# A change to a kernel

A Trainium2 kernel in raw Bass. Each change is traced through the code before it is run; then its result is given, and at the end why.

## The inputs

From the reference program:

~~~python
kernel_name = 'mk_vit_tower_cls_d4_tok_img1024_r4_e944b1'
~~~

The reference program's inputs, by name, type and shape:

~~~text
x: float32 [8, 256, 256, 1]
cls_tok: float32 [1, 1, 256]
L0_tok_Wa: float32 [1024, 1]
L0_tok_ba: float32 [1]
L0_tok_Wd1: float32 [3072, 3]
L0_tok_bd1: float32 [3]
L0_tok_Wd2: float32 [12288, 3]
L0_tok_bd2: float32 [3]
L0_tok_Wd3: float32 [49152, 3]
L0_tok_bd3: float32 [3]
L0_attn_Wk: float32 [64, 256]
L0_attn_Wv: float32 [64, 256]
L0_attn_Wq: float32 [64, 256]
L0_attn_Wg: float32 [1, 256]
L0_attn_bg: float32 [1]
L0_attn_Wo: float32 [256, 64]
L0_ffn_norm_scale: float32 [256]
L0_ffn_w_router: float32 [8, 256]
L0_ffn_w_up: float32 [8, 1024, 256]
L0_ffn_w_down: float32 [8, 256, 512]
L1_attn_Wq_down: float32 [256, 1024]
L1_attn_Wk_down: float32 [256, 1024]
L1_attn_Wv_down: float32 [256, 1024]
L1_attn_Wq_up_c: float32 [64, 8]
L1_attn_Wq_up_e: float32 [64, 8]
L1_attn_Wk_up_c: float32 [64, 8]
L1_attn_Wk_up_e: float32 [64, 8]
L1_attn_Wv_up: float32 [64, 16]
L1_attn_Wc: float32 [256, 256]
L1_ffn_w_router: float32 [16, 256]
L1_ffn_gate_up_proj: float32 [16, 256, 1024]
L1_ffn_down_proj: float32 [16, 512, 256]
L1_ffn_w_gate: float32 [512, 256]
L1_ffn_w_up: float32 [512, 256]
L1_ffn_w_down: float32 [256, 512]
L2_attn_Win_f: float32 [1024, 256]
L2_attn_convw_f: float32 [512, 4]
L2_attn_convb_f: float32 [512]
L2_attn_Wx_f: float32 [80, 512]
L2_attn_Wdt_f: float32 [512, 16]
L2_attn_bdt_f: float32 [512]
L2_attn_Alog_f: float32 [512, 32]
L2_attn_Dp_f: float32 [512]
L2_attn_Wout_f: float32 [256, 512]
L2_attn_ln_g_f: float32 [256]
L2_attn_ln_b_f: float32 [256]
L2_attn_Win_b: float32 [1024, 256]
L2_attn_convw_b: float32 [512, 4]
L2_attn_convb_b: float32 [512]
L2_attn_Wx_b: float32 [80, 512]
L2_attn_Wdt_b: float32 [512, 16]
L2_attn_bdt_b: float32 [512]
L2_attn_Alog_b: float32 [512, 32]
L2_attn_Dp_b: float32 [512]
L2_attn_Wout_b: float32 [256, 512]
L2_attn_ln_g_b: float32 [256]
L2_attn_ln_b_b: float32 [256]
L2_attn_Wfuse: float32 [256, 512]
L2_attn_bfuse: float32 [256]
L2_ffn_gate_w: float32 [8, 256]
L2_ffn_down_w: float32 [8, 64, 256]
L2_ffn_down_b: float32 [8, 64]
L2_ffn_up_w: float32 [8, 256, 64]
L2_ffn_up_b: float32 [8, 256]
L3_attn_W_Q: float32 [256, 256]
L3_attn_W_K: float32 [256, 256]
L3_attn_W_V: float32 [256, 256]
L3_attn_W_K_prime: float32 [256, 256]
L3_attn_W_O: float32 [256, 256]
L3_attn_alpha: float32 []
L3_ffn_router_w: float32 [32, 256]
L3_ffn_router_b: float32 [32]
L3_ffn_weights1: float32 [32, 256, 64]
L3_ffn_bias1: float32 [32, 64]
L3_ffn_weights2: float32 [32, 64, 256]
L3_ffn_bias2: float32 [32, 256]
~~~

## The kernel

This version passes the check below. Parts that the changes do not touch are left out, as marked.

~~~python
from contextlib import ExitStack
import numpy as np
import concourse.bass as bass
from concourse import mybir
F32 = mybir.dt.float32
BF16 = mybir.dt.bfloat16
U32 = mybir.dt.uint32
ALU = mybir.AluOpType
ACT = mybir.ActivationFunctionType
AX = mybir.AxisListType.X
P = 128
B = 8
D = 256
C = D // P
IMG = 256
T = IMG + 1
TP = 3 * P
BANK = 512
NEG = -1.0e30
class Turn:
    def __init__(self, i, per, credit=0):
        self.i, self.per, self.credit = i, per, credit
    def __call__(self, n):
        return self.i * self.per + (n + self.credit)
def signal(nc, ctx, name):
    return ctx.enter_context(nc.semaphore(name))
class Link:
    def __init__(self, eng, sem):
        self.eng, self.sem, self.i, self.per, self.k, self.done = eng, sem, None, 0, 0, 0
    def __call__(self, ins):
        ins.then_inc(self.sem, 1)
        self.k += 1
        at = self.done + self.k
        self.eng.wait_ge(self.sem, at if self.i is None else self.i * self.per + at)
    def enter(self, i, per):
        self.done, self.k, self.i, self.per = self.done + self.k, 0, i, per
    def leave(self, rounds):
        assert self.k == self.per, (self.k, self.per)
        self.done, self.k, self.i = self.done + rounds * self.per, 0, None
def settle(eng, k):
    eng.sem_inc(k.passed, 1)
def clear(nc, k, sems):
    with nc.Block() as block:
        @block.vector
        def _(dve):
            for sem in [*sems, *k.shared]:
                dve.sem_clear(sem)
# ... lines 48 to 52 left out
        def _(sp):
            sp.dma_start(k.cls[:], cls_tok).then_inc(k.loads, 16)
            sp.wait_ge(k.loads, 16)
        @block.vector
        def _(dve):
            nc.vector.memset(k.ones[:], 1.0)
            nc.vector.memset(k.mean[:], 1.0 / D)
            nc.vector.memset(k.eps[:, 0:1], 1e-5)
            nc.vector.memset(k.eps[:, 1:2], 1e-6)
            nc.vector.memset(k.xb[:], 0.0)
            nc.vector.memset(k.ident[:], 0.0).then_inc(k.const_set, 1)
        @block.gpsimd
        def _(pool):
            pool.wait_ge(k.const_set, 1)
            nc.gpsimd.affine_select(out=k.ident[:], in_=k.ident[:], compare_op=ALU.not_equal, fill=1.0,
                                    base=0, pattern=[[-1, P]], channel_multiplier=1).then_inc(k.const_set, 1)
            pool.wait_ge(k.const_set, 2)
def section_tokens(nc, k, img, wa, wd, tok_b):
    rows = [IMG >> l for l in range(4)]
    cols = [8 >> l for l in range(4)]
    BB = 2
    G = 32
    with ExitStack() as ctx:
        sb = lambda name, shape: ctx.enter_context(nc.sbuf_tensor("tok_" + name, shape, F32))
# ... lines 77 to 91 left out
        sums = ctx.enter_context(nc.psum_tensor("tok_sums", [P, BANK], F32))
        back = nc.dram_tensor("tok_back", [B, D, IMG], F32).ap()
# ... lines 94 to 97 left out
        with nc.Block() as block:
# ... lines 99 to 114 left out
            def _(pe):
                pe.wait_ge(dots, 1)
                nc.tensor.matmul(sums[:, 0:20], group[:], part[:], start=True, stop=True).then_inc(summed, 1)
            @block.scalar
            def _(act):
                act.wait_ge(logits, 1)
                nc.scalar.activation(ex[:], lg[:], ACT.Exp).then_inc(exped, 1)
            @block.vector
            def _(dve):
# ... lines 124 to 133 left out
                for l in (1, 2, 3):
                    R, N = cols[l], rows[l]
# ... lines 136 to 163 left out
                ins.then_inc(dots, 1)
                dve.wait_ge(summed, 1)
                nc.vector.tensor_tensor(lg[:, 0:18].rearrange("p (l b s) -> p l b s", b=BB, s=3),
                                        sums[:, 0:18].rearrange("p (l b s) -> p l b s", b=BB, s=3),
# ... lines 168 to 172 left out
                link(nc.vector.tensor_reduce(mx[:], lg3, AX, ALU.max))
                nc.vector.tensor_tensor(lg3, lg3, mx[:].unsqueeze(2).broadcast_to([P, 6, 3]), ALU.subtract).then_inc(logits, 1)
                dve.wait_ge(exped, 1)
                nc.vector.tensor_scalar(ex[:, 18:20], ex[:, 18:20], 1.0, None, ALU.add)
# ... lines 177 to 188 left out
                for l in (3, 2, 1):
                    R, N = cols[l], rows[l]
# ... lines 191 to 209 left out
def layer_norm(nc, k, block, after=None):
    sq, rstd, ps = [k.ln_sq, k.ln_cen], k.ln_rstd, k.ln_ps
    def tensor(pe):
        def mean(i):
            if i:
                pe.wait_ge(k.ln_cent, i)
            for c in range(C):
                ins = nc.tensor.matmul(ps[:, 0, 0:T], k.mean[:], k.h[:, c, i:i + 1, :], start=(c == 0), stop=(c == C - 1))
            ins.then_inc(k.ln_mean, 1)
        def variance(i):
            pe.wait_ge(k.ln_sqd, i + 1)
            if i:
                pe.wait_ge(k.ln_log, i)
            for c in range(C):
                ins = nc.tensor.matmul(ps[:, 1, 0:T], k.mean[:], sq[i % 2][:, c, :], start=(c == 0), stop=(c == C - 1))
            ins.then_inc(k.ln_var, 1)
# ... lines 226 to 232 left out
        def square(i):
            act.wait_ge(k.ln_cent, i + 1)
            if i >= 2:
                act.wait_ge(k.ln_var, i - 1)
            nc.scalar.activation(sq[i % 2][:], k.x[:, :, i, :], ACT.Square).then_inc(k.ln_sqd, 1)
        def root(i):
            act.wait_ge(k.ln_var, i + 1)
            if i:
                act.wait_ge(k.ln_free, i + 1)
            nc.scalar.activation(rstd[:], ps[:, 1, 0:T], ACT.Ln, bias=k.eps[:, 0:1]).then_inc(k.ln_log, 1)
            act.wait_ge(k.ln_log, i + 1)
            nc.scalar.activation(rstd[:], rstd[:], ACT.Exp, scale=-0.5).then_inc(k.ln_std, 1)
# ... lines 245 to 249 left out
    def vector(dve):
        def center(i):
            dve.wait_ge(k.ln_mean, i + 1)
            nc.vector.tensor_tensor(k.x[:, :, i, :], k.h[:, :, i, :], ps[:, 0, 0:T].unsqueeze(1).broadcast_to([P, C, T]), ALU.subtract).then_inc(k.ln_cent, 1)
        def normalize(i):
            dve.wait_ge(k.ln_std, i + 1)
            nc.vector.tensor_tensor(k.x[:, :, i, :], k.x[:, :, i, :], rstd[:].unsqueeze(1).broadcast_to([P, C, T]), ALU.mult).then_inc(k.ln_free, 1)
        dve.sem_inc(k.ln_free, 1)
        center(0)
# ... lines 259 to 263 left out
def section_memory(nc, k, wqv, wk, wg, bg, wo):
    M = 64
    SC = 1.0 / (M ** 0.5) / (T ** 0.5)
    with ExitStack() as ctx:
        sb = lambda name, shape: ctx.enter_context(nc.sbuf_tensor("mem_" + name, shape, F32))
        ps = lambda name, shape: ctx.enter_context(nc.psum_tensor("mem_" + name, shape, F32))
# ... lines 270 to 286 left out
        with nc.Block() as block:
            @block.sync
            def _(sp):
                for dst, src in ((w_qv[:], wqv), (w_k[:], wk), (w_g[:], wg), (w_o[:], wo), (nbg[:], bg.partition_broadcast(P))):
                    sp.dma_start(dst, src).then_inc(s["w_in"], 16)
            @block.gpsimd
            def _(pool):
                nc.gpsimd.memset(mask[:], SC).then_inc(s["mask_set"], 1)
                pool.wait_ge(s["mask_set"], 1)
                nc.gpsimd.affine_select(out=mask[:], in_=mask[:], compare_op=ALU.is_ge, fill=0.0, base=0,
                                        pattern=[[1, T]], channel_multiplier=-1).then_inc(s["mask_set"], 1)
                with pool.Fori(0, B) as i:
                    pool.wait_ge(k.ln_free, i + 2)
                    pool.wait_ge(s["keys_out"], i + 1)
                    nc.gpsimd.tensor_copy(k.xb[:, :, 0:T], k.x[:, :, bass.ds(i, 1), :].rearrange("p c o t -> p c (o t)")).then_inc(s["x_in"], 1)
            @block.tensor
            def _(pe):
# ... lines 304 to 307 left out
                with pe.Fori(0, B) as i:
# ... lines 309 to 322 left out
                    nc.tensor.matmul(p_s1[:, 0:T - P], v_t[:, P:2 * P], q_t[:, P:T], start=True, stop=True)
                    nc.tensor.matmul(p_s1[0:1, 256:257], v_t[:, 2 * P:T], q_t[:, 2 * P:T], start=True, stop=True).then_inc(s["scored"], 1)
                    pe.wait_ge(s["weighed"], i + 1)
                    pe.wait_ge(s["keys_out"], i + 2)
                    nc.tensor.matmul(p_r[0:M, 0:T], keys[:, 0, :], wei[:, 0, :], start=True, stop=False)
                    nc.tensor.matmul(p_r[0:M, 0:T], keys[:, 1, :], wei[:, 1, :], start=False, stop=False)
                    nc.tensor.matmul(p_r[0:M, 0:T], keys[0:1, 2, :], wei[0:1, 2, :], start=False, stop=True).then_inc(s["readed"], 1)
                    pe.wait_ge(s["reads_out"], i + 1)
                    for c in range(C):
# ... lines 332 to 390 left out
TL = TP - P + 32
def section_attention(nc, k, tag, causal, scale, con, w_q, w_k, w_v, w_o, fold=None, rope=None, w_k2=None, alpha=None):
    A = 2 if w_k2 is not None else 1
    NQ = 2 + (A - 1)
    with ExitStack() as ctx:
        sb = lambda name, shape, dt=F32: ctx.enter_context(nc.sbuf_tensor(tag + "_" + name, shape, dt))
        ps = lambda name, shape: ctx.enter_context(nc.psum_tensor(tag + "_" + name, shape, F32))
        NR = 2 if rope else 1
# ... lines 399 to 420 left out
        NEGI, SH, SEL, MQ, MK = 0, 1, 3, 4, 5
# ... lines 422 to 424 left out
        NU = G * NQ + 2
        NS = HEADS * A
        NT = NU + 2 * NS
        NX = G * A + G + G * A
# ... lines 429 to 432 left out
        with nc.Block() as block:
# ... lines 434 to 453 left out
            def _(pool):
                pool.wait_ge(k.ln_free, B + 1)
                with pool.Fori(0, B) as i:
                    pool.wait_ge(s["x_free"], i + 1)
                    nc.gpsimd.tensor_copy(k.xb[:, :, 0:T], k.x[:, :, bass.ds(i, 1), :].rearrange("p c o t -> p c (o t)"))
                    nc.gpsimd.tensor_copy(xl[:], k.x[:, :, bass.ds(i, 1), T - 1:T].rearrange("p c o t -> p c (o t)").broadcast_to([P, C, P])).then_inc(s["x_in"], 1)
            @block.tensor
            def _(pe):
# ... lines 462 to 549 left out
                    def denominators(n):
                        pe.wait_ge(s["o_free"], o_free(n + 1))
                        pe.wait_ge(s["og_done"], og_done(n))
                        ins = nc.tensor.matmul(k.ln_ps[:, 0, 0:T], cst[:, SEL, :], os_[:, n % 2, :], start=True, stop=True)
                        ins.then_inc(s["r_done"], 1)
# ... lines 555 to 614 left out
                    def out_copy(m):
                        act.wait_ge(s["o_done"], o_done(m + 1))
                        act.wait_ge(s["og_done"], og_done(m - 1)) if m else None
                        nc.scalar.copy(os_[:, m % 2, :], po[:, 0:T]).then_inc(s["o_free"], 1)
# ... lines 619 to 740 left out
def DVE_LINKS(rope, A):
    return (G * 2 if rope else 0) + G * A + (G if A == 2 else 0)
def route_images(nc, k, s, r, E, w_r, top, p_l, p_t, gates, order):
    mx, ix, fx, hot, g, e = r["mx"], r["ix"], r["fx"], r["hot"], r["g"], r["e"]
    def pool_body(pool, i):
        if order is not None:
            pool.wait_ge(order, i + 2)
        pool.wait_ge(s["xb_free"], i + 1)
        nc.gpsimd.tensor_copy(k.xb[:, :, 0:T], k.x[:, :, bass.ds(i, 1), :].rearrange("p c o t -> p c (o t)")).then_inc(s["x_in"], 1)
    def tensor_body(pe, i):
        pe.wait_ge(s["x_in"], i + 1)
        pe.wait_ge(s["l_free"], i + 1)
        for t in range(3):
            for c in range(C):
                ins = nc.tensor.matmul(p_l[:, t * E:t * E + E], k.xb[:, c, t * P:t * P + P], w_r[:, c, :], start=(c == 0), stop=(c == C - 1))
        ins.then_inc(s["logits"], 1)
        pe.wait_ge(s["gated"], i + 1)
        pe.wait_ge(s["t_free"], i + 1)
        for t in range(3):
            ins = nc.tensor.transpose(p_t[0:E, t * P:t * P + P], g[:, t, :], k.ident[:])
        ins.then_inc(s["turned"], 1)
    def scalar_body(act, i):
        if top != "one":
            act.wait_ge(s["e_in"], i + 1)
            nc.scalar.activation(e[:], e[:], ACT.Exp).then_inc(s["e_out"], 1)
        act.wait_ge(s["turned"], i + 1)
        nc.scalar.copy(gates[0:E, bass.ds(i, 1), :].rearrange("e o t -> e (o t)"), p_t[0:E, 0:T]).then_inc(s["t_free"], 1)
    def vector_body(dve, link, i):
# ... lines 769 to 798 left out
        if top == "sigmoid1":
            nc.vector.tensor_tensor(g[:], hot[:, 0], mx[:, :, 0:1].broadcast_to([P, 3, E]), ALU.mult).then_inc(s["gated"], 1)
            return
        link(nc.vector.tensor_tensor(mx[:, :, 1:2], e[:], mx[:, :, 0:1], ALU.mult))
# ... lines 803 to 807 left out
ROUTE_SIGS = "x_in xb_free l_free logits gated t_free turned e_in e_out".split()
def route_tiles(sb, E):
    r = {n: sb(n, sh) for n, sh in (("lg", [P, 3, E]), ("mx", [P, 3, 8]), ("fx", [P, 3, 2]), ("hot", [P, 2, 3, E]),
                                    ("g", [P, 3, E]), ("e", [P, 3, 1]), ("iota", [P, E]), ("rb", [P, E]))}
    r["ix"] = sb("ix", [P, 3, 8], U32)
    return r
def section_moe(nc, k, tag, E, top, w_router, w_up, w_down, iota, scale=None, shared=False):
    HID = 512
    J = HID // P
    NE = E + (1 if shared else 0)
    rms = top == "softmax2"
    with ExitStack() as ctx:
        sb = lambda name, shape, dt=F32: ctx.enter_context(nc.sbuf_tensor(tag + "_" + name, shape, dt))
        ps = lambda name, shape: ctx.enter_context(nc.psum_tensor(tag + "_" + name, shape, F32))
# ... lines 822 to 838 left out
        g_dram = nc.dram_tensor(tag + "_gates_dram", [NE, B * T], F32).ap()
# ... lines 840 to 846 left out
        with nc.Block() as block:
            @block.sync
            def _(sp):
# ... lines 850 to 853 left out
                def load(e, u, win):
                    sp.dma_start(up[:, u], w_up[e] if isinstance(e, int) else w_up[bass.ds(e, 1)].rearrange("o p c f -> p (o c) f")).then_inc(win, 16)
                    sp.dma_start(down[:, u], w_down[e] if isinstance(e, int) else w_down[bass.ds(e, 1)].rearrange("o p c f -> p (o c) f")).then_inc(win, 16)
# ... lines 857 to 859 left out
                def load_e(e, u, win):
                    load(e, u, win)
                    row = g_dram[e] if isinstance(e, int) else g_dram[bass.ds(e, 1)].rearrange("o n -> (o n)")
                    sp.dma_start(gb[:, u].rearrange("p b t -> p (b t)"), row.partition_broadcast(P)).then_inc(win, 16)
                for u in range(2):
                    load_e(u, u, s["w_in%d" % u])
                NP = (NE - 2) // 2
# ... lines 867 to 882 left out
                def feed(n, q, v, u):
                    pool.wait_ge(s["d_done"], 2 * n + 1)
                    for o in range(2):
                        xo = k.x[:, :, bass.ds(q * 2 + o, 1), :].rearrange("p c o t -> p c (o t)")
                        go = gb[:, u, bass.ds(q * 2 + o, 1), :].broadcast_to([P, C, T])
                        ins = nc.gpsimd.tensor_tensor(xs[:, v, o], xo, go, ALU.mult)
                    ins.then_inc(s["xs_in"], 1)
# ... lines 890 to 928 left out
                def down_half(n, j, u):
                    for o in range(2):
                        pe.wait_ge(s["h_done"], n * (2 * J) + 2 * j + o + 3)
                        if j == 0:
                            pe.wait_ge(s["d_free"], 2 * n + o + 1)
                        for c in range(C):
                            ins = nc.tensor.matmul(p_d[o][:, c, 0:T], down[:, u, j, c * P:c * P + P], hid[:, o, j % 2, :],
                                                   start=(j == 0), stop=(j == J - 1))
                        if j == J - 1:
                            ins.then_inc(s["d_done"], 1)
# ... lines 939 to 1025 left out
DI, NS_, RK, KC = 512, 32, 16, 4
DJ = DI // P
NQ_ = 8
QN = NS_ // NQ_
TU = T + KC - 1
def section_mamba(nc, k, con, dirs, bfuse):
    with ExitStack() as ctx:
        sb = lambda name, shape, dt=F32: ctx.enter_context(nc.sbuf_tensor("ssm_" + name, shape, dt))
        ps = lambda name, shape: ctx.enter_context(nc.psum_tensor("ssm_" + name, shape, F32))
        w_in, w_x = sb("win", [P, C, 2 * DI]), sb("wx", [P, DJ, 2 * NS_ + RK])
        w_dt = sb("wdt", [2 * NS_ + RK, DI])
        w_out, w_fu = sb("wout", [P, DJ, D]), sb("wfu", [P, C, D])
        cols = sb("cols", [P, DJ, KC + 3])
        a_n = sb("an", [P, DJ, NS_])
        lnc = sb("lnc", [P, 3, C])
        eye3 = sb("eye3", [3 * NS_, NS_])
        sel = sb("sel", [3 * NS_, NS_, P], BF16)
        u_in = sb("uin", [P, DJ, TU])
        uc2, zs2, dt2, dtu2 = (sb(n, [P, 2, DJ, T]) for n in ("uc", "zs", "dt", "dtu"))
        bc_r = sb("bcr", [2 * NS_, T])
        part = sb("part", [2 * NS_, 3, T], BF16)
        bst2, cst2 = sb("bst", [3 * NS_, 2, T], BF16), sb("cst", [3 * NS_, 2, T], BF16)
        rank = sb("rank", [2 * NS_ + RK, T])
        cb = sb("cb", [P, NS_, T])
        da = sb("da", [P, 2, NQ_, T])
        hs = sb("hs", [P, 2, NQ_, T])
        hc = sb("hc", [P, 2, NQ_, T])
        e1, e2 = sb("e1", [P, DJ, T]), sb("e2", [P, DJ, T])
        pb = ps("pb", [P, 4, BANK])
        py = ps("py", [P, 2, BANK])
        pm = k.ln_ps
        names = ("w_in sel_set rates x_in x_free proj_done proj_free conv_done uc_done xd_done xd_out parts stacked dt_done "
                 "dt_free dt_exp dt_set c_done c_free b_done b_free da_done b_set hc_done y_free ys_done o_done o_out "
                 "t_done cent sqd var std normed f_done f_out head_link tail_link main_link act_head act_tail").split()
        s = {n: signal(nc, ctx, "ssm_" + n) for n in names}
        ln_tensor, ln_scalar, ln_vector = layer_norm(nc, k, None)
        NCH = DJ * QN
        def images(eng, body):
            body(0, 0, False, True)
            with eng.Fori(0, (B - 2) // 2) as m:
                body(2 * m + 1, 1, True, True)
                body(2 * m + 2, 0, True, True)
            body(B - 1, 1, True, False)
        def per_image(eng, sem, i, per):
            n = [0]
            def link(ins):
                n[0] += 1
                assert n[0] <= per
                ins.then_inc(sem, 1)
                eng.wait_ge(sem, i * per + n[0])
            return link
        for d, w in enumerate(dirs):
            n_w = 9 + (d == 0)
            with nc.Block() as block:
                @block.sync
                def _(sp):
                    for dst, src in ((w_in[:], w["win"]), (w_x[:], w["wx"]), (w_dt[2 * NS_:], w["wdt"]), (w_out[:], w["wout"]),
                                     (w_fu[:], w["wfu"]), (cols[:], w["cols"]), (a_n[:], w["alog"]), (lnc[:, 0:2], w["ln"]),
                                     (lnc[:, 2], bfuse)):
                        sp.dma_start(dst, src).then_inc(s["w_in"], 16)
                    if d == 0:
                        sp.dma_start(eye3[:], con["sel"]).then_inc(s["w_in"], 16)
                @block.gpsimd
                def _(pool):
                    if d == 0:
                        pool.wait_ge(k.ln_free, B + 1)
                    pool.sem_inc(s["hc_done"], 2)
                    def take(i):
                        dst = k.xb[:, :, 0:T] if d == 0 else k.xb[:, :, T - 1::-1]
                        nc.gpsimd.tensor_copy(dst, k.x[:, :, bass.ds(i, 1), :].rearrange("p c o t -> p c (o t)")).then_inc(s["x_in"], 1)
                    def body(i, v, before, after):
                        scanned, summed, c_free = Turn(i, 4 * NCH, 2), Turn(i, NCH, 2), Turn(i, NS_, 2)
                        for n in range(NCH):
                            j, q = n // QN, n % QN
                            if n == 2 and after:
                                pool.wait_ge(s["x_free"], i + 1)
                                settle(pool, k)
                                take(i + 1)
                            if j == 0:
                                pool.wait_ge(s["c_free"], c_free(NQ_ * (q + 1)))
                            pool.wait_ge(s["b_free"], scanned(4 * n + 4))
                            pool.wait_ge(s["y_free"], summed(n - 1))
                            nc.gpsimd.tensor_tensor(hc[:, n % 2], hs[:, n % 2], cb[:, q * NQ_:(q + 1) * NQ_, :], ALU.mult).then_inc(s["hc_done"], 1)
                    take(0)
                    images(pool, body)
                @block.tensor
                def _(pe):
                    if d == 0:
                        ln_tensor(pe)
                        pe.wait_ge(s["sel_set"], 1)
                    pe.wait_ge(s["w_in"], 16 * n_w)
                    def project(i, lo_, hi_):
                        pf = Turn(i, 8, 2)
                        for n in range(lo_, hi_):
                            pe.wait_ge(s["proj_free"], pf(n - 1))
                            for c in range(C):
                                ins = nc.tensor.matmul(pm[:, n % 2, 0:T], w_in[:, c, n * P:n * P + P], k.xb[:, c, 0:T], start=(c == 0), stop=(c == C - 1))
                            ins.then_inc(s["proj_done"], 1)
                    def b_c_rank(i, v):
                        pe.wait_ge(s["proj_free"], Turn(i, 8, 2)(8))
                        pe.wait_ge(s["uc_done"], i + 1)
                        for j in range(DJ):
                            ins = nc.tensor.matmul(pm[0:2 * NS_ + RK, 0, 0:T], w_x[:, j, :], uc2[:, v, j, :], start=(j == 0), stop=(j == DJ - 1))
                        ins.then_inc(s["xd_done"], 1)
                    def time_step(i):
                        pe.wait_ge(s["xd_out"], i + 1)
                        pe.wait_ge(s["parts"], 3 * i + 2)
                        r = slice(2 * NS_, 2 * NS_ + RK)
                        df = Turn(i, DJ, 2)
                        for j in range(DJ):
                            pe.wait_ge(s["dt_free"], df(j - 1))
                            nc.tensor.matmul(pm[:, j % 2, 0:T], w_dt[r, j * P:j * P + P], rank[r, :], start=True, stop=True).then_inc(s["dt_done"], 1)
                    def spread_c(i, v, q):
                        cf = Turn(i, NS_, 2)
                        if q == 0:
                            pe.wait_ge(s["dt_free"], Turn(i, DJ, 2)(DJ))
                        for n in range(NQ_ * q, NQ_ * q + NQ_):
                            pe.wait_ge(s["c_free"], cf(n - 1))
                            nc.tensor.matmul(pm[:, n % 2, 0:T], sel[:, n, :], cst2[:, v, :], start=True, stop=True).then_inc(s["c_done"], 1)
                    def spread_b(i, v, n):
                        bf_ = Turn(i, 4 * NCH, 2)
                        for m in range(4):
                            pe.wait_ge(s["b_free"], bf_(4 * n + m - 1))
                            for o in range(2):
                                st = (n % QN) * NQ_ + 2 * m + o
                                ins = nc.tensor.matmul(pb[:, 2 * (m % 2) + o, 0:T], sel[:, st, :], bst2[:, v, :], start=True, stop=True)
                            ins.then_inc(s["b_done"], 1)
                    def total(i, n):
                        j, q = n // QN, n % QN
                        pe.wait_ge(s["hc_done"], Turn(i, NCH, 2)(n + 1))
                        if q == 0:
                            pe.wait_ge(s["ys_done"], Turn(i, DJ, 2)(j - 1))
                        for m in range(NQ_):
                            ins = nc.tensor.matmul(py[:, j % 2, 0:T], k.ident[:], hc[:, n % 2, m, :], start=(q == 0 and m == 0), stop=(q == QN - 1 and m == NQ_ - 1))
                        ins.then_inc(s["y_free"], 1)
                    def tail(i, v, step):
                        if step == 0:
                            pe.wait_ge(s["ys_done"], Turn(i, DJ, 2)(DJ))
                            for c in range(C):
# ... lines 1165 to 1183 left out
                    def body(i, v, before, after):
                        pe.wait_ge(s["stacked"], i + 1)
                        for n in range(NCH):
                            spread_b(i, v, n)
                            if n < QN:
                                spread_c(i, v, n)
                            if before and n in (4, 5, 6, 8):
                                if n == 4:
                                    pe.wait_ge(s["c_free"], Turn(i, NS_, 2)(NS_))
                                tail(i - 1, 1 - v, {4: 0, 5: 1, 6: 2, 8: 3}[n])
                            if after:
                                if n == 9:
                                    if before:
                                        pe.wait_ge(s["f_out"], i)
                                    else:
                                        pe.wait_ge(s["c_free"], Turn(i, NS_, 2)(NS_))
                                    pe.wait_ge(s["x_in"], i + 2)
                                    project(i + 1, 0, 4)
                                if n == 11:
                                    project(i + 1, 4, 8)
                                if n == 12:
                                    b_c_rank(i + 1, 1 - v)
                                if n == 13:
                                    time_step(i + 1)
                            if n >= 2:
                                total(i, n - 2)
                        total(i, NCH - 2)
                        total(i, NCH - 1)
                    pe.wait_ge(s["x_in"], 1)
                    project(0, 0, 8)
                    b_c_rank(0, 0)
                    time_step(0)
                    images(pe, body)
                    pe.wait_ge(s["c_free"], Turn(B - 1, NS_, 2)(NS_))
                    for step in range(4):
                        tail(B - 1, 1, step)
                @block.scalar
                def _(act):
# ... lines 1222 to 1228 left out
                    act.sem_inc(s["proj_free"], 2)
                    act.sem_inc(s["c_free"], 2)
                    def take_u(i):
                        for n in range(DJ):
                            act.wait_ge(s["proj_done"], Turn(i, 8)(n + 1))
                            nc.scalar.copy(u_in[:, n, KC - 1:TU], pm[:, n % 2, 0:T]).then_inc(s["proj_free"], 1)
                    def take_z(i, v):
                        for n in range(DJ):
                            act.wait_ge(s["proj_done"], Turn(i, 8)(DJ + n + 1))
                            nc.scalar.activation(zs2[:, v, n, :], pm[:, n % 2, 0:T], ACT.Silu).then_inc(s["proj_free"], 1)
                        act.wait_ge(s["conv_done"], i + 1)
                        nc.scalar.activation(uc2[:, v], e1[:], ACT.Silu).then_inc(s["uc_done"], 1)
                        act.preload_act_table_set("natural_log_exp_and_others")
                    def stack(i, v):
                        act.wait_ge(s["xd_done"], i + 1)
                        r = slice(2 * NS_, 2 * NS_ + RK)
                        nc.scalar.copy(rank[r, :], pm[r, 0, 0:T]).then_inc(s["xd_out"], 1)
                        act.wait_ge(s["parts"], 3 * i + 3)
                        for m in range(3):
                            nc.scalar.copy(bst2[NS_ * m:NS_ * m + NS_, v, :], part[0:NS_, m, :])
                            ins = nc.scalar.copy(cst2[NS_ * m:NS_ * m + NS_, v, :], part[NS_:2 * NS_, m, :])
                        ins.then_inc(s["stacked"], 1)
                    def soften(i, v):
                        hlink = per_image(act, s["act_head"], i, 2)
                        act.wait_ge(s["dt_free"], Turn(i, DJ, 2)(DJ))
                        hlink(nc.scalar.activation(e1[:], dt2[:, v], ACT.Abs))
                        hlink(nc.scalar.activation(e1[:], e1[:], ACT.Exp, scale=-1.0))
                        nc.scalar.activation(e2[:], e1[:], ACT.Ln, bias=k.ones[:, 0:1]).then_inc(s["dt_exp"], 1)
                    def tail(i, step):
                        if step == 0:
                            act.wait_ge(s["o_done"], i + 1)
                            nc.scalar.copy(k.ln_sq[:], pm[:, :, 0:T]).then_inc(s["o_out"], 1)
                        if step == 1:
                            act.wait_ge(s["cent"], i + 1)
                            nc.scalar.activation(k.ln_sq[:], k.ln_cen[:], ACT.Square).then_inc(s["sqd"], 1)
                        if step == 2:
                            act.wait_ge(s["var"], i + 1)
                            per_image(act, s["act_tail"], i, 1)(nc.scalar.activation(k.ln_rstd[:], pm[:, 1, 0:T], ACT.Ln, bias=k.eps[:, 0:1]))
                            nc.scalar.activation(k.ln_rstd[:], k.ln_rstd[:], ACT.Exp, scale=-0.5).then_inc(s["std"], 1)
                    def body(i, v, before, after):
                        act.wait_ge(s["dt_set"], i + 1)
                        for n in range(NCH):
                            j, q = n // QN, n % QN
                            if before or n:
                                act.wait_ge(s["b_free"], Turn(i, 4 * NCH, 2)(4 * n - 4))
                            for m in range(NQ_):
                                st = q * NQ_ + m
                                ins = nc.scalar.activation(da[:, n % 2, m, 1:T], dt2[:, v, j, 1:T], ACT.Exp, scale=a_n[:, j, st:st + 1])
                            ins.then_inc(s["da_done"], 1)
                            if n < QN:
                                for m in range(NQ_ * n, NQ_ * n + NQ_):
                                    act.wait_ge(s["c_done"], Turn(i, NS_)(m + 1))
                                    nc.scalar.copy(cb[:, m, :], pm[:, m % 2, 0:T]).then_inc(s["c_free"], 1)
                            if before and n in (4, 6, 7):
                                tail(i - 1, {4: 0, 6: 1, 7: 2}[n])
                            if after:
                                if n == 9:
                                    take_u(i + 1)
                                if n == 11:
                                    take_z(i + 1, 1 - v)
                                if n == 12:
                                    stack(i + 1, 1 - v)
                                if n == 13:
                                    soften(i + 1, 1 - v)
# ... lines 1293 to 1299 left out
                @block.vector
                def _(dve):
                    if d == 0:
                        ln_vector(dve)
                        dve.wait_ge(k.ln_free, B + 1)
                    link = Link(dve, k.dve_link)
                    link(nc.vector.memset(u_in[:, :, 0:KC - 1], 0.0))
                    link(nc.vector.memset(da[:, :, :, 0:1], 0.0))
                    dve.wait_ge(s["w_in"], 16 * n_w)
                    if d == 0:
                        nc.vector.tensor_copy(sel[:], eye3[:].unsqueeze(2).broadcast_to([3 * NS_, NS_, P])).then_inc(s["sel_set"], 1)
                    nc.vector.tensor_scalar_min(a_n[:], a_n[:], 83.0).then_inc(s["rates"], 1)
                    dve.sem_inc(s["b_free"], 2)
                    dve.sem_inc(s["y_free"], 2)
                    dve.sem_inc(s["ys_done"], 2)
                    dve.sem_inc(s["dt_free"], 2)
                    def conv(i, hlink):
                        dve.wait_ge(s["proj_free"], Turn(i, 8, 2)(DJ))
                        for j in range(DJ):
                            ins = nc.vector.tensor_scalar(e1[:, j, :], u_in[:, j, 0:T], cols[:, j, 0:1], cols[:, j, KC:KC + 1], ALU.mult, ALU.add)
                        hlink(ins)
                        for m in range(1, KC):
                            for j in range(DJ):
                                ins = nc.vector.scalar_tensor_tensor(out=e1[:, j, :], in0=u_in[:, j, m:m + T], scalar=cols[:, j, m:m + 1], in1=e1[:, j, :], op0=ALU.mult, op1=ALU.add)
                            if m < KC - 1:
                                hlink(ins)
                        ins.then_inc(s["conv_done"], 1)
                    def split(i, hlink):
                        dve.wait_ge(s["xd_done"], i + 1)
                        r = slice(0, 2 * NS_)
                        hlink(nc.vector.tensor_copy(part[:, 0, :], pm[r, 0, 0:T]))
                        dve.sem_inc(s["x_free"], 1)
                        nc.vector.tensor_tensor(bc_r[:], pm[r, 0, 0:T], part[:, 0, :], ALU.subtract).then_inc(s["parts"], 1)
                        dve.wait_ge(s["parts"], 3 * i + 1)
                        nc.vector.tensor_copy(part[:, 1, :], bc_r[:]).then_inc(s["parts"], 1)
                        dve.wait_ge(s["parts"], 3 * i + 2)
                        hlink(nc.vector.tensor_tensor(bc_r[:], bc_r[:], part[:, 1, :], ALU.subtract))
                        nc.vector.tensor_copy(part[:, 2, :], bc_r[:]).then_inc(s["parts"], 1)
                    def take_dt(i, v):
                        for j in range(DJ):
                            dve.wait_ge(s["dt_done"], Turn(i, DJ)(j + 1))
                            nc.vector.tensor_scalar(dt2[:, v, j, :], pm[:, j % 2, 0:T], cols[:, j, KC + 1:KC + 2], None, ALU.add).then_inc(s["dt_free"], 1)
                    def soften(i, v, hlink):
                        dve.wait_ge(s["dt_exp"], i + 1)
                        hlink(nc.vector.tensor_scalar(dtu2[:, v], e1[:], -0.5, 1.0, ALU.mult, ALU.add))
                        hlink(nc.vector.tensor_tensor(e1[:], e1[:], dtu2[:, v], ALU.mult))
                        hlink(nc.vector.tensor_tensor(e1[:], e1[:], e2[:], ALU.max))
                        hlink(nc.vector.scalar_tensor_tensor(out=dt2[:, v], in0=dt2[:, v], scalar=0.0, in1=e1[:], op0=ALU.max, op1=ALU.add))
                        hlink(nc.vector.tensor_tensor(dtu2[:, v], dt2[:, v], uc2[:, v], ALU.mult))
                        dve.sem_inc(s["dt_set"], 1)
                    def out_chunk(i, v, j):
                        dve.wait_ge(s["y_free"], Turn(i, NCH, 2)((j + 1) * QN))
                        nc.vector.scalar_tensor_tensor(out=uc2[:, v, j, :], in0=uc2[:, v, j, :], scalar=cols[:, j, KC + 2:KC + 3], in1=py[:, j % 2, 0:T], op0=ALU.mult, op1=ALU.add).then_inc(s["main_link"], 1)
                        dve.wait_ge(s["main_link"], Turn(i, DJ)(j + 1))
                        nc.vector.tensor_tensor(zs2[:, v, j, :], zs2[:, v, j, :], uc2[:, v, j, :], ALU.mult).then_inc(s["ys_done"], 1)
                    def tail(i, step):
                        if step == 0:
                            dve.wait_ge(s["t_done"], i + 1)
                            nc.vector.tensor_tensor(k.ln_cen[:], k.ln_sq[:], pm[:, 0, 0:T].unsqueeze(1).broadcast_to([P, C, T]), ALU.subtract).then_inc(s["cent"], 1)
                        if step == 1:
                            dve.wait_ge(s["std"], i + 1)
                            per_image(dve, s["tail_link"], i, 1)(nc.vector.tensor_tensor(k.ln_cen[:], k.ln_cen[:], k.ln_rstd[:].unsqueeze(1).broadcast_to([P, C, T]), ALU.mult))
                            for c in range(C):
                                ins = nc.vector.tensor_scalar(k.ln_cen[:, c, :], k.ln_cen[:, c, :], lnc[:, 0, c:c + 1], lnc[:, 1, c:c + 1], ALU.mult, ALU.add)
                            ins.then_inc(s["normed"], 1)
                        if step == 2:
                            dve.wait_ge(s["f_done"], i + 1)
                            for c in range(C):
                                hb = k.h[:, c, bass.ds(i, 1), :].rearrange("p o t -> p (o t)")
                                if d == 0:
                                    ins = nc.vector.scalar_tensor_tensor(out=hb, in0=pm[:, c, 0:T], scalar=lnc[:, 2, c:c + 1], in1=hb, op0=ALU.add, op1=ALU.add)
                                else:
                                    ins = nc.vector.tensor_tensor(hb, hb, pm[:, c, T - 1::-1], ALU.add)
                            ins.then_inc(s["f_out"], 1)
                    def body(i, v, before, after):
                        hlink = per_image(dve, s["head_link"], i + 1, 10)
                        for n in range(NCH):
                            j, q = n // QN, n % QN
                            dve.wait_ge(s["hc_done"], Turn(i, NCH, 2)(n - 1))
                            for m in range(4):
                                b2 = pb[:, 2 * (m % 2):2 * (m % 2) + 2, 0:T]
                                dve.wait_ge(s["b_done"], Turn(i, 4 * NCH)(4 * n + m + 1))
                                nc.vector.tensor_tensor(b2, b2, dtu2[:, v, j:j + 1, :].broadcast_to([P, 2, T]), ALU.mult).then_inc(s["b_set"], 1)
                                if m == 0:
                                    dve.wait_ge(s["da_done"], Turn(i, NCH)(n + 1))
                                dve.wait_ge(s["b_set"], Turn(i, 4 * NCH)(4 * n + m + 1))
                                for o in range(2):
                                    ins = nc.vector.tensor_tensor_scan(hs[:, n % 2, 2 * m + o, :], da[:, n % 2, 2 * m + o, :], b2[:, o, :], 0.0, ALU.mult, ALU.add)
                                ins.then_inc(s["b_free"], 1)
                            if q == 2 and j:
                                out_chunk(i, v, j - 1)
                            if n == 2 and before:
                                out_chunk(i - 1, 1 - v, DJ - 1)
                            if before and n in (5, 7, 8):
                                tail(i - 1, {5: 0, 7: 1, 8: 2}[n])
                            if after:
                                if n == 10:
                                    conv(i + 1, hlink)
                                if n == 12:
                                    split(i + 1, hlink)
                                if n == 13:
                                    take_dt(i + 1, 1 - v)
                                if n == 14:
                                    soften(i + 1, 1 - v, hlink)
# ... lines 1404 to 1413 left out
def section_adapters(nc, k, w_g, w_d, b_d, w_u, b_u):
    E, BN = 8, 64
    HC = E * BN // P
    with ExitStack() as ctx:
        sb = lambda name, shape, dt=F32: ctx.enter_context(nc.sbuf_tensor("ada_" + name, shape, dt))
        ps = lambda name, shape: ctx.enter_context(nc.psum_tensor("ada_" + name, shape, F32))
# ... lines 1420 to 1425 left out
        lg, ex = sb("lg", [P, E]), sb("ex", [P, E])
        st = sb("st", [P, 4])
        mx, ix, fx = sb("mx", [P, 8]), sb("ix", [P, 8], U32), sb("fx", [P, 2])
        hot = sb("hot", [P, 2, E])
# ... lines 1430 to 1437 left out
        with nc.Block() as block:
            @block.sync
            def _(sp):
                for dst, src in ((wg[:], w_g), (wd[:], w_d), (wu[:], w_u), (bd[:], b_d), (bu[:], b_u), (iota[:], k.iota[0:E].partition_broadcast(P))):
                    sp.dma_start(dst, src).then_inc(s["w_in"], 16)
# ... lines 1443 to 1484 left out
            def _(dve):
# ... lines 1486 to 1493 left out
                with dve.Fori(0, B) as i:
# ... lines 1495 to 1498 left out
                    link(nc.vector.tensor_reduce(st[:, 0:1], pl[:, 0:E], AX, ALU.max))
                    nc.vector.tensor_scalar(lg[:], pl[:, 0:E], st[:, 0:1], None, ALU.subtract).then_inc(s["sm_in"], 1)
                    dve.wait_ge(s["sm_out"], i + 1)
                    link(nc.vector.tensor_reduce(st[:, 1:2], ex[:], AX, ALU.add))
# ... lines 1503 to 1539 left out
def section_switch(nc, k, w_r, b_r, w_1, b_1, w_2, b_2):
    E, HID = 32, 64
    EP = E // 2
    with ExitStack() as ctx:
        sb = lambda name, shape, dt=F32: ctx.enter_context(nc.sbuf_tensor("sw_" + name, shape, dt))
        ps = lambda name, shape: ctx.enter_context(nc.psum_tensor("sw_" + name, shape, F32))
        r = route_tiles(sb, E)
        wr, w1, w2 = sb("wr", [P, C, E]), sb("w1", [P, EP, C, P]), sb("w2", [P, EP, D])
        b1, b2 = sb("b1", [P, EP]), sb("b2", [E, D])
# ... lines 1549 to 1554 left out
        py = ps("py", [P, C, BANK])
        p_l, p_t = ph[:, 0, :], ph[:, 1, :]
        g_dram = nc.dram_tensor("sw_gates_dram", [E, B, T], F32).ap()
# ... lines 1558 to 1560 left out
        with nc.Block() as block:
            @block.sync
            def _(sp):
                for dst, src in ((wr[:], w_r), (r["rb"][:], b_r.partition_broadcast(P)), (r["iota"][:], k.iota[0:E].partition_broadcast(P)),
                                 (w1[:], w_1), (w2[:], w_2), (b1[:], b_1), (b2[:], b_2)):
                    sp.dma_start(dst, src).then_inc(s["r_in"], 16)
                sp.wait_ge(s["t_free"], B + 1)
                sp.dma_start(g_dram, gates[:]).then_inc(s["g_out"], 16)
                sp.wait_ge(s["g_out"], 16)
                with sp.Fori(0, B) as i:
                    sp.wait_ge(s["gb_free"], i * EP + 2)
                    for half in range(2):
                        src = g_dram.rearrange("(q o) b t -> o b q t", o=2)[half, bass.ds(i, 1)].rearrange("u q t -> (u q) t")
                        sp.dma_start(gb[64 * half:64 * half + 64], src.partition_broadcast(64)).then_inc(s["gb_in"], 16)
            @block.gpsimd
            def _(pool):
                pool.wait_ge(k.ln_free, B + 1)
                with pool.Fori(0, B) as i:
                    pool_body(pool, i)
# ... lines 1580 to 1590 left out
                    def second(q):
                        pe.wait_ge(s["h_done"], hd(q + 1))
                        if q == 0:
                            pe.wait_ge(s["y_free"], i + 1)
                            for c in range(C):
                                nc.tensor.matmul(py[:, c, 0:T], b2[:, c * P:c * P + P], gi, start=True, stop=False)
                        for c in range(C):
                            ins = nc.tensor.matmul(py[:, c, 0:T], w2[:, q, c * P:c * P + P], hid[:, q % 2, :], start=False, stop=(q == EP - 1))
                        return ins
# ... lines 1600 to 1608 left out
            def _(act):
# ... lines 1610 to 1615 left out
                with act.Fori(0, B) as i:
                    for q in range(EP):
                        act.wait_ge(s["u_done"], i * EP + q + 1)
                        act.wait_ge(s["gb_free"], i * EP + q + 1)
                        nc.scalar.activation(hr[:, q % 2, :], ph[:, q % 2, 0:T], ACT.Relu, bias=b1[:, q:q + 1]).then_inc(s["u_free"], 1)
                    act.wait_ge(s["y_done"], i + 1)
                    nc.scalar.activation(yr[:], py[:, :, 0:T], ACT.Relu).then_inc(s["y_act"], 1)
# ... lines 1623 to 1647 left out
def build(nc, a, out, last):
    with ExitStack() as ctx:
        sb = lambda name, shape, dt=F32: ctx.enter_context(nc.sbuf_tensor(name, shape, dt))
# ... lines 1651 to 1667 left out
        k.ln_ps = ctx.enter_context(nc.psum_tensor("ln_ps", [P, 2, BANK], F32))
# ... lines 1669 to 1693 left out
            def _(sp):
                sp.dma_start(out, k.h[:]).then_inc(k.stored, 16)
                sp.wait_ge(k.stored, 16)
def kmajor(w):
    K, M = w.shape
    return np.ascontiguousarray(w.reshape(K // P, P, M).transpose(1, 0, 2))
def kmajors(w):
    E, K, M = w.shape
    return np.ascontiguousarray(w.reshape(E, K // P, P, M).transpose(0, 2, 1, 3))
def pad_rows(w):
    M = w.shape[1]
    q = w.reshape(G, J4, DH, M)
    return np.concatenate([q, np.zeros_like(q)], axis=2).reshape(G, P, M).transpose(1, 0, 2)
def pad_cols(w):
    K = w.shape[0]
    q = w.reshape(K, HEADS, DH)
    return kmajor(np.concatenate([q, np.zeros_like(q)], axis=2).reshape(K, HEADS * 32))
def rope_tables():
    freq = (1.0 / np.float32(10000.0) ** (np.arange(0, 8, 2, dtype=np.float32) / np.float32(8))).astype(np.float32)
    ang = np.arange(T, dtype=np.float32)[:, None] * freq[None, :]
    ang = np.concatenate([ang, ang], axis=1).T
    cos, sin = np.ones((32, T), np.float32), np.zeros((32, T), np.float32)
    cos[8:16] = np.cos(ang)
    sin[8:16] = np.sin(ang) * np.array([-1, 1] * 4, np.float32)[:, None]
    return np.stack([np.tile(cos, (4, 1)), np.tile(sin, (4, 1))], axis=1)
# ... lines 1719 to 1731 left out
def layouts(i):
# ... lines 1733 to 1781 left out
    a["sel"] = np.tile(np.eye(NS_, dtype=np.float32), (3, 1))
# ... lines 1783 to 1797 left out
LAST = 9
def kernel(**inputs):
    import concourse.bacc as _bacc
    from concourse.bass_utils import run_bass_kernel_spmd as _run
    nc = _bacc.Bacc("TRN2", target_bir_lowering=False, num_devices=1)
    arrays = layouts({n: np.asarray(v) for n, v in inputs.items()})
    aps = {n: nc.dram_tensor("in_" + n, v.shape, mybir.dt.from_np(v.dtype), kind="ExternalInput").ap() for n, v in arrays.items()}
    out = nc.dram_tensor("out", (P, C, B, T), F32, kind="ExternalOutput").ap()
    build(nc, aps, out, LAST)
    r = _run(nc, [{"in_" + n: v for n, v in arrays.items()}], core_ids=[0])
    return r.results[0]["out"].transpose(2, 3, 1, 0).reshape(B, T, D)
~~~

## The check

Each version is built for the chip and then run in the instruction-level simulator with its race detector on. The run must end, and the outputs must be finite and agree with the reference within bounds. A version can fail by a data race, a semaphore race, a deadlock, NaN or inf, wrong values, a read of memory that it has not written, or a refusal by the build. The simulator fills memory that was never written with NaN and refuses most reads of bytes that still belong to an earlier tile.

## Change 1, to the kernel above

~~~diff
--- before.py
+++ after.py
@@ -1094,7 +1094,7 @@
                         dst = k.xb[:, :, 0:T] if d == 0 else k.xb[:, :, T - 1::-1]
                         nc.gpsimd.tensor_copy(dst, k.x[:, :, bass.ds(i, 1), :].rearrange("p c o t -> p c (o t)")).then_inc(s["x_in"], 1)
                     def body(i, v, before, after):
-                        scanned, summed, c_free = Turn(i, 4 * NCH, 2), Turn(i, NCH, 2), Turn(i, NS_, 2)
+                        scanned, summed, c_free = Turn(i, NQ_ * NCH, 4), Turn(i, NCH, 2), Turn(i, NS_, 2)
                         for n in range(NCH):
                             j, q = n // QN, n % QN
                             if n == 2 and after:
@@ -1103,7 +1103,7 @@
                                 take(i + 1)
                             if j == 0:
                                 pool.wait_ge(s["c_free"], c_free(NQ_ * (q + 1)))
-                            pool.wait_ge(s["b_free"], scanned(4 * n + 4))
+                            pool.wait_ge(s["b_free"], scanned(NQ_ * n + NQ_))
                             pool.wait_ge(s["y_free"], summed(n - 1))
                             nc.gpsimd.tensor_tensor(hc[:, n % 2], hs[:, n % 2], cb[:, q * NQ_:(q + 1) * NQ_, :], ALU.mult).then_inc(s["hc_done"], 1)
                     take(0)
@@ -1143,13 +1143,11 @@
                             pe.wait_ge(s["c_free"], cf(n - 1))
                             nc.tensor.matmul(pm[:, n % 2, 0:T], sel[:, n, :], cst2[:, v, :], start=True, stop=True).then_inc(s["c_done"], 1)
                     def spread_b(i, v, n):
-                        bf_ = Turn(i, 4 * NCH, 2)
-                        for m in range(4):
-                            pe.wait_ge(s["b_free"], bf_(4 * n + m - 1))
-                            for o in range(2):
-                                st = (n % QN) * NQ_ + 2 * m + o
-                                ins = nc.tensor.matmul(pb[:, 2 * (m % 2) + o, 0:T], sel[:, st, :], bst2[:, v, :], start=True, stop=True)
-                            ins.then_inc(s["b_done"], 1)
+                        bf_ = Turn(i, NQ_ * NCH, 4)
+                        for m in range(NQ_):
+                            pe.wait_ge(s["b_free"], bf_(NQ_ * n + m - 3))
+                            st = (n % QN) * NQ_ + m
+                            nc.tensor.matmul(pb[:, m % 4, 0:T], sel[:, st, :], bst2[:, v, :], start=True, stop=True).then_inc(s["b_done"], 1)
                     def total(i, n):
                         j, q = n // QN, n % QN
                         pe.wait_ge(s["hc_done"], Turn(i, NCH, 2)(n + 1))
@@ -1270,7 +1268,7 @@
                         for n in range(NCH):
                             j, q = n // QN, n % QN
                             if before or n:
-                                act.wait_ge(s["b_free"], Turn(i, 4 * NCH, 2)(4 * n - 4))
+                                act.wait_ge(s["b_free"], Turn(i, NQ_ * NCH, 4)(NQ_ * n - NQ_))
                             for m in range(NQ_):
                                 st = q * NQ_ + m
                                 ins = nc.scalar.activation(da[:, n % 2, m, 1:T], dt2[:, v, j, 1:T], ACT.Exp, scale=a_n[:, j, st:st + 1])
@@ -1309,7 +1307,7 @@
                     if d == 0:
                         nc.vector.tensor_copy(sel[:], eye3[:].unsqueeze(2).broadcast_to([3 * NS_, NS_, P])).then_inc(s["sel_set"], 1)
                     nc.vector.tensor_scalar_min(a_n[:], a_n[:], 83.0).then_inc(s["rates"], 1)
-                    dve.sem_inc(s["b_free"], 2)
+                    dve.sem_inc(s["b_free"], 4)
                     dve.sem_inc(s["y_free"], 2)
                     dve.sem_inc(s["ys_done"], 2)
                     dve.sem_inc(s["dt_free"], 2)
@@ -1373,19 +1371,22 @@
                             ins.then_inc(s["f_out"], 1)
                     def body(i, v, before, after):
                         hlink = per_image(dve, s["head_link"], i + 1, 10)
+                        def load_b(g):
+                            b1 = pb[:, g % 4, 0:T]
+                            dve.wait_ge(s["b_done"], Turn(i, NQ_ * NCH)(g + 1))
+                            nc.vector.tensor_tensor(b1, b1, dtu2[:, v, g // (NQ_ * QN), :], ALU.mult).then_inc(s["b_set"], 1)
                         for n in range(NCH):
                             j, q = n // QN, n % QN
                             dve.wait_ge(s["hc_done"], Turn(i, NCH, 2)(n - 1))
-                            for m in range(4):
-                                b2 = pb[:, 2 * (m % 2):2 * (m % 2) + 2, 0:T]
-                                dve.wait_ge(s["b_done"], Turn(i, 4 * NCH)(4 * n + m + 1))
-                                nc.vector.tensor_tensor(b2, b2, dtu2[:, v, j:j + 1, :].broadcast_to([P, 2, T]), ALU.mult).then_inc(s["b_set"], 1)
+                            for m in range(NQ_):
+                                if m == 0 and n in (0, 14):
+                                    load_b(NQ_ * n)
+                                if NQ_ * n + m + 1 not in (NQ_ * 14, NQ_ * NCH):
+                                    load_b(NQ_ * n + m + 1)
                                 if m == 0:
                                     dve.wait_ge(s["da_done"], Turn(i, NCH)(n + 1))
-                                dve.wait_ge(s["b_set"], Turn(i, 4 * NCH)(4 * n + m + 1))
-                                for o in range(2):
-                                    ins = nc.vector.tensor_tensor_scan(hs[:, n % 2, 2 * m + o, :], da[:, n % 2, 2 * m + o, :], b2[:, o, :], 0.0, ALU.mult, ALU.add)
-                                ins.then_inc(s["b_free"], 1)
+                                dve.wait_ge(s["b_set"], Turn(i, NQ_ * NCH)(NQ_ * n + m + 1))
+                                nc.vector.tensor_tensor_scan(hs[:, n % 2, m, :], da[:, n % 2, m, :], pb[:, m % 4, 0:T], 0.0, ALU.mult, ALU.add).then_inc(s["b_free"], 1)
                             if q == 2 and j:
                                 out_chunk(i, v, j - 1)
                             if n == 2 and before:
~~~

### Trace

1. The hunks in order, with NQ_=8, QN=4, DJ=4, NCH=16, NS_=32.
- Pool `body`: `scanned` becomes `Turn(i, 128, 4)` and the wait becomes `scanned(8n+8)` on `b_free`.
- PE `spread_b`: one matmul per state into `pb[:, m % 4]`, waiting on `b_free` and incrementing `b_done` each time.
- ACT `body`: the `b_free` wait that guards `da[:, n % 2]`.
- DVE start: the credit on `b_free` goes from 2 to 4.
- DVE `body`: `load_b(g)` multiplies one PSUM bank in place by `dtu2` and increments `b_set`. It runs one state ahead of the scan. The scan is one state per `b_free` increment.

2. PE against DVE on the four banks. Let g = 8n+m. The PE wait is `bf_(NQ_ * n + m - 3)`, which is 128i + g + 1. Less the credit of 4, that requires g-3 scans of the image, so scans through g-4.
- g=0..3 in image 0 need 1..4 and are met by the credit. g=4 needs 5, so scan 0, the last reader of bank 0. g=127 needs 128, so scan 123, and 123%4 = 127%4 = 3.
- At image 1, g=0 needs 129, so 125 scans, which covers scan 124 on bank 0.
- 8n is a multiple of 4, so `m % 4` equals `g % 4` in PE, load and scan alike. PE never shares a bank with DVE, since the increment sits on the reading scan.

3. Coverage of the loads. n=0, m=0 loads 0, then 1. m=1 loads 2. At n=13, m=7 the next index is 112 = `NQ_ * 14` and is skipped; n=14, m=0 loads 112 and then 113. n=15, m=7 would load 128 and is skipped. Each g in 0..127 is loaded once, in order. The `b_set` increment of g makes it 128i+g+1, and the scan waits for exactly that. Load g+1 is already issued, but ScalarE and VectorE queues are strict FIFO in the Trainium skill's page on the PSUM, and both increments come from the same queue in order. Could the value be met by load g+1 in place of g? No: g+1 can only raise it to the next value after g has raised it.

4. Read-after-write on DVE. Load g writes the bank and scan g reads it after the `b_set` wait; the Vector page of the Trainium skill names a semaphore among what removes a stale read between dependent DVE instructions. The multiply `dtu2[:, v, g // (NQ_ * QN), :]` takes index g//32: 31 gives 0, 32 gives 1, 127 gives 3. The look-ahead across a j boundary (g=32 loaded in n=3) therefore takes j=1, as its scan does. Shapes are [P,T] on both sides, with one PSUM input each for multiply and scan, and fp32 output. Legal.

5. `dtu2[:, v]` for image i was written by `soften(i, v, ...)` at n=14 of image i-1 and linked. Soften of i+1 writes half 1-v. The loads of image i read only half v, and none crosses an image.

6. Pool and ACT counts. Pool at n=0 waits 12, so 8 scans: chunk 0 whole. At n=15 it waits 132, so 128. ACT waits 8n-8+4, so chunks through n-2, the last readers of `da[:, n % 2]`. n=1 in image 0 gives 4, met by the credit. n=0 in a later image gives 120 scans of the earlier one, chunks 0..14. `hs[:, n % 2]` is still guarded by the `hc_done` wait ahead of the scans.

7. `cb` is rewritten by ACT in chunks 0..3 of the next image. Does the guard through `b_free` survive? Chunk 0 follows the scans of chunk 14, whose DVE start waited for `Turn(i, NCH, 2)(13)`, so Pool chunks 0..12. Chunk 12 was the last reader of `cb[:, 0:8]`. Chunk 1 follows the scans of chunk 15, hence Pool 13. Same distances as before.

8. Deadlock is the new danger: before scan 8n+7, DVE now waits for PE's first matmul of chunk n+1. PE must leave its chunk n without anything DVE does after its own chunk n. Each chunk:
- n=0..3: `spread_c` needs ACT copies after `da(n)`, which needs scans through n-2. `total(n-2)` needs Pool chunk n-2, complete before DVE's chunk n. `ys_done` for `total(0)` needs `out_chunk` 2 of the earlier image, done at its n=14.
- n=4: `tail` step 0 waits for `ys_done` of the earlier image, given at DVE n=2, and `c_free` from ACT chunk 3.
- n=5, 6, 8: the PE tail's lines are left out. DVE partners are at ends 5 (`cent`), 7 (`normed`) and 8 (`f_out`); ACT's at 4 (`o_out`), 6 (`sqd`), 7 (`std`). Mean in step 1, variance in step 2 and fusion in step 3 would each need only something earlier: `o_out` from ACT 4, `sqd` after `cent` from DVE end 5, `normed` from DVE end 7. The step bodies are not seen.
- n=6 also runs `total(4)`, whose `ys_done` needs `out_chunk(i - 1, 1 - v, DJ - 1)` from DVE n=2.
- n=9: `f_out` is from DVE end 8; `project` 2 and 3 need `take_u` at ACT 9, after `da(9)`, which needs scans through chunk 7.
- n=10: `total(8)` needs `out_chunk` 0, from DVE n=6.
- n=11: `project` 6, 7 need `take_z` 0, 1 at ACT 11, before its `conv_done` wait.
- n=12: `uc_done` needs `conv_done`, from DVE end 10.
- n=13: `time_step` j=2 waits for `dt_free`, which comes from `take_dt` at DVE end 13. A load of 112 in chunk 13 would close a cycle, and that index is the one excluded.
- n=14: `total(12)` needs Pool 12, already waited for by DVE, and `out_chunk` 1 from n=10. Load 120 is reachable.
- n=15: no look-ahead; `total(14)` and `total(15)` follow once scans finish.

9. Look-ahead inside a chunk: load g+1 needs matmul g+1, which needs scans through g-3. DVE has issued scans through g-1, so no cycle. The placement before the `da_done` wait at m=0 is harmless, since matmul 8n+1 needs scans only through 8n-3, and ACT `da(n)` does not depend on DVE chunk n.

10. In chunk 14, is load 112 reachable at its start? PE must finish `time_step` (all `dt_free` given at DVE end 13) and `total(11)`, whose Pool chunk 11 is finished. ACT's `soften` at 13 waits for the same `dt_free` and then computes `da(14)`. Reachable.

11. Between the directions, the clearing lines are left out; the same semaphore names stay in `names`, and the final `b_free` is 1028. The Trainium skill does not say what the largest semaphore value is. No printed wait on `b_free`, `b_done` or `b_set` keeps the old factor of 64.

12. Weighing: bank reuse, counts and coverage all agree. The riskiest access is the look-ahead load at a chunk boundary, closed by `not in (NQ_ * 14, NQ_ * NCH)` together with the load at `n in (0, 14)`. What remains is the unseen PE tail, whose step order fits no cycle. The forecast is that the version runs to the end with unchanged values.

Verdict before the run: it passes the check (chance of passing: 88 in 100).

### Result

The version passed the check. It also gave the right result on a Trainium2 chip.

## Why change 1 passed

A near version deadlocked:

~~~text
DeadlockException: Deadlock detected!
simulate(): machine quiescent with 58 timeline(s) still parked — deadlock:
  core 0 I-10396: parked on SemWait { wait: SyncWait { sync_type: semaphore, id: 229, ant_name: Some("ssm_b_done"), wait_mode: sem_ge_imm, wait_value: Some(113), wait_reg: None }, receive_overhead_ns: 7 }
  core 0 I-13056: parked on SemWait { wait: SyncWait { sync_type: semaphore, id: 97, ant_name: Some("barrier_Pool_Activation_PE_DVE_SP_release"), wait_mode: sem_ge_imm, wait_value: Some(1), wait_reg: None }, receive_overhead_ns: 0 }
[cut]
~~~

From that version to this one:

~~~diff
--- before.py
+++ after.py
@@ -1380,7 +1380,7 @@
                             dve.wait_ge(s["hc_done"], Turn(i, NCH, 2)(n - 1))
                             for m in range(NQ_):
-                                if m == 0 and n == 0:
-                                    load_b(0)
-                                if NQ_ * n + m + 1 < NQ_ * NCH:
+                                if m == 0 and n in (0, 14):
+                                    load_b(NQ_ * n)
+                                if NQ_ * n + m + 1 not in (NQ_ * 14, NQ_ * NCH):
                                     load_b(NQ_ * n + m + 1)
                                 if m == 0:
~~~

The fragile place is the look-ahead across a chunk boundary. In chunk 13, PE runs `time_step(i + 1)` before it issues chunk 14's `spread_b`. For image 0, its j=2 trip waits for `dt_free` at 4+1+2 = 7, but only 2+4 = 6 have been given. The seventh comes from `take_dt`, which VectorE runs at the end of its own chunk 13. A load of state 112 inside chunk 13 would wait for a matmul that PE issues only after that.

`not in (NQ_ * 14, NQ_ * NCH)` keeps the load out, and `n in (0, 14)` issues it once `take_dt` is done. The other loads ahead meet no such loop in the printed lines.

The near version used `NQ_ * n + m + 1 < NQ_ * NCH`, so at n=13, m=7 it called `load_b(112)`, whose wait in image 0 is 112+1 = 113. The message shows exactly that: I-10396 parked on `ssm_b_done` at 113. The message does not print the PE side; that it is parked on `dt_free` is read from the code and is likely. The deciding rule comes from the code: each engine issues its queue in order, so a wait must not precede the work that its producer needs.

The trace in hindsight. The forecast was right. Step 8 decided it: it found the `time_step` wait on `dt_free` and named index 112 as the one excluded, the cycle that the near run then hit. Step 3 counted each load once, and step 10 showed that the delayed load can be reached. Step 2's bank counts hold: g=127 waits for 128, which is 124 scans, through scan 123. Steps 8 and 12 rested on the left-out PE `tail` lines, and step 11 on the left-out clearing lines and the semaphore limit. The pass in the simulator and the right result on the chip settle those doubts for this program.

To carry over. When a load is moved one item ahead in an engine's loop, check every boundary where the producing engine does other work first. If that work waits for something the consuming engine issues after the moved load, the two deadlock.
